# A change to a kernel

A Trainium2 kernel in Tile. Each change is traced through the code before it is run; then its result is given, and at the end why.

## The inputs

From the reference program:

~~~python
kernel_name = 'mk_conv_seq_d2_conv_nhwc64_633ae2'
~~~

The reference program's inputs, by name, type and shape:

~~~text
x: float32 [8, 128, 128, 64]
L0_conv_w_q: float32 [64, 8]
L0_conv_b_q: float32 [8]
L0_conv_w_k: float32 [64, 8]
L0_conv_b_k: float32 [8]
L0_conv_w_v: float32 [64, 64]
L0_conv_b_v: float32 [64]
L0_conv_gamma: float32 [1]
L1_conv_g1: float32 [64]
L1_conv_b1: float32 [64]
L1_conv_g2: float32 [64]
L1_conv_b2: float32 [64]
L1_conv_w_te: float32 [64, 128]
L1_conv_b_te: float32 [128]
L1_conv_w_fc: float32 [256, 256]
L1_conv_b_fc: float32 [256]
L1_conv_w_tp: float32 [128, 64]
L1_conv_b_tp: float32 [64]
L1_conv_w_fe: float32 [64, 128]
L1_conv_b_fe: float32 [128]
L1_conv_w_dw: float32 [3, 3, 1, 128]
L1_conv_b_dw: float32 [128]
L1_conv_w_fp: float32 [128, 64]
L1_conv_b_fp: float32 [64]
~~~

## The kernel

This version passes the check below.

~~~python
from contextlib import ExitStack
import numpy as np
import concourse.bass as bass
import concourse.tile as tile
from concourse import mybir
from concourse._compat import with_exitstack
from concourse.masks import make_identity
F32 = mybir.dt.float32
BF16 = mybir.dt.bfloat16
AF = mybir.ActivationFunctionType
ALU = mybir.AluOpType
AX = mybir.AxisListType
PSUM = bass.MemoryType.PSUM
DRAM = bass.MemoryType.DRAM
P = 128
C = 64
D8 = 8
HID = 128
R = 32
NBLK = P // R
NEG = -1.0e30
EPS = 1e-3
KWS = [0, 64] + list(range(1, 64))
NKW = len(KWS)
CH = 8
MLP_STEPS = 20
NORM_FROM = 20
def dft_tables():
    n = np.arange(P)
    kw = np.array(KWS)
    ang = 2.0 * np.pi * (np.outer(n, kw) % P) / P
    rw = np.stack([np.cos(ang), -np.sin(ang), -np.cos(ang)], axis=2).reshape(P, 3 * NKW)
    full = 2.0 * np.pi * (np.outer(n, n) % P) / P
    cos, sin = np.cos(full), np.sin(full)
    k = np.arange(64)
    back = 2.0 * np.pi * (np.outer(k, n) % P) / P
    re = 2.0 * np.cos(back) / P
    re[0] = 1.0 / P
    im = -2.0 * np.sin(back) / P
    im[0] = np.where(n % 2 == 0, 1.0, -1.0) / P
    idw = np.concatenate([re, im], axis=0)
    out = np.concatenate([rw, cos, sin, cos / P, sin / P, -sin / P, idw], axis=1)
    return np.ascontiguousarray(out.astype(np.float32))
TBL_W = 3 * NKW + 6 * P
def attention(tc, nc, x, w_q, b_q, w_k, b_k, w_v, b_v, gamma, x2):
    NB = x.shape[0]
    with ExitStack() as ctx:
        const = ctx.enter_context(tc.tile_pool(name="a_const", bufs=1))
        xpool = ctx.enter_context(tc.tile_pool(name="a_x", bufs=8))
        big = ctx.enter_context(tc.tile_pool(name="a_big", bufs=1))
        p2 = ctx.enter_context(tc.tile_pool(name="a_p2", bufs=2))
        p4 = ctx.enter_context(tc.tile_pool(name="a_p4", bufs=4))
        ps_e = ctx.enter_context(tc.tile_pool(name="a_pse", bufs=2, space=PSUM))
        ps_m = ctx.enter_context(tc.tile_pool(name="a_psm", bufs=4, space=PSUM))
        ident = const.tile([P, P], F32, tag="ident", name="ident")
        make_identity(nc, ident)
        identb = const.tile([P, P], BF16, tag="identb", name="identb")
        nc.vector.tensor_copy(identb, ident)
        negb = const.tile([P, P], BF16, tag="negb", name="negb")
        nc.vector.tensor_scalar_mul(negb, ident, NEG)
        wq = const.tile([P, 64], F32, tag="wq", name="wq")
        wk = const.tile([P, 64], F32, tag="wk", name="wk")
        bq = const.tile([P, 1], F32, tag="bq", name="bq")
        bk = const.tile([P, 1], F32, tag="bk", name="bk")
        wv = const.tile([P, 2, C + 1], F32, tag="wv", name="wv")
        bv = const.tile([P, 2, C + 1], F32, tag="bv", name="bv")
        gam = const.tile([P, 1], F32, tag="gam", name="gam")
        nc.gpsimd.memset(wq, 0.0)
        nc.gpsimd.memset(wk, 0.0)
        nc.gpsimd.memset(wv, 0.0)
        nc.gpsimd.memset(bv, 1.0)
        nc.gpsimd.memset(bq, 0.0)
        nc.gpsimd.memset(bk, 1.0)
        nc.sync.dma_start(out=gam, in_=gamma.unsqueeze(0).to_broadcast([P, 1]))
        for s in range(2):
            nc.sync.dma_start(out=wq[64 * s : 64 * s + 64, 32 * s : 32 * s + D8], in_=w_q)
            nc.sync.dma_start(out=wk[64 * s : 64 * s + 64, 32 * s : 32 * s + D8], in_=w_k)
            nc.sync.dma_start(out=wv[64 * s : 64 * s + 64, s, 0:C], in_=w_v)
            nc.sync.dma_start(out=bv[:, s, 0:C], in_=b_v.unsqueeze(0).to_broadcast([P, C]))
        for q in range(4):
            nc.sync.dma_start(out=bq[32 * q : 32 * q + D8, :], in_=b_q.unsqueeze(1))
            nc.sync.dma_start(out=bk[32 * q : 32 * q + D8, :], in_=b_k.unsqueeze(1))
        nc.vector.tensor_scalar_mul(wv, wv, gam)
        for s in range(2):
            nc.vector.tensor_scalar_mul(bv[:, s, 0:C], bv[:, s, 0:C], gam)
        wv2 = wv.rearrange("p s c -> p (s c)")
        bv2 = bv.rearrange("p s c -> p (s c)")
        def load(task):
            b, way, blk = task
            xb = xpool.tile([P, R, C], F32, tag="xb", name="xb")
            lo = blk * R
            if way == "H":
                nc.sync.dma_start(out=xb, in_=x[b, :, lo : lo + R, :])
            else:
                nc.sync.dma_start(out=xb, in_=x[b, lo : lo + R, :, :].rearrange("h w c -> w h c"))
            return xb
        class Block:
            pass
        def stage1(xb, mneg):
            s = Block()
            s.qt = p2.tile([P, 8, P], F32, tag="qt", name="qt")
            s.kt = p2.tile([P, 8, P], F32, tag="kt", name="kt")
            s.v = p2.tile([P, R, C + 1], F32, tag="v", name="v")
            xts = {}
            for ic in range(2):
                for g in range(2):
                    jc = 2 * g + ic
                    tp = ps_m.tile([P, 4, P], F32, tag="mm", name="tp")
                    for jj in range(4):
                        r = 2 * (4 * jc + jj)
                        nc.tensor.transpose(
                            tp[:, jj, :], xb[:, r : r + 2, :].rearrange("p s c -> p (s c)"), ident
                        )
                    xt = p4.tile([P, 4, P], F32, tag="xt", name="xt")
                    nc.vector.tensor_copy(xt, tp)
                    xts[g] = xt
                    yield s
                    vps = ps_e.tile([P, 2, 512], F32, tag="e", name="vps")
                    for jj in range(4):
                        o = (jj % 2) * 130
                        nc.tensor.matmul(
                            vps[:, jj // 2, o : o + 130], lhsT=xt[:, jj, :], rhs=wv2, start=True, stop=True
                        )
                    nc.vector.tensor_tensor(
                        s.v[:, 8 * jc : 8 * jc + 8, :].rearrange("p (a b s) c -> p a b (s c)", a=2, b=2),
                        vps[:, :, 0:260].rearrange("p a (b z) -> p a b z", b=2),
                        bv2.unsqueeze(1).unsqueeze(1).to_broadcast([P, 2, 2, 130]),
                        ALU.add,
                    )
                    yield s
                for w_, b_, t_ in ((wq, bq, s.qt), (wk, bk, s.kt)):
                    pq = ps_m.tile([P, 512], F32, tag="mm", name="pq")
                    for g in range(2):
                        nc.tensor.matmul(
                            pq[64 * g : 64 * g + 64, :],
                            lhsT=w_,
                            rhs=xts[g].rearrange("p j w -> p (j w)"),
                            start=True,
                            stop=True,
                        )
                    nc.scalar.activation(
                        t_[:, 4 * ic : 4 * ic + 4, :].rearrange("p i w -> p (i w)"), pq, AF.Identity, bias=b_
                    )
                yield s
            for q in range(4):
                e = ps_e.tile([P, 8, P], F32, tag="e", name="e1")
                rows = slice(32 * q, 32 * q + D8)
                for i in range(8):
                    nc.tensor.matmul(
                        e[:, i, :], lhsT=s.qt[rows, i, :], rhs=s.kt[rows, i, :], start=True, stop=True
                    )
                nc.vector.tensor_reduce(
                    mneg.rearrange("p (g i s) -> p g s i", g=2, s=2)[:, q // 2, q % 2, :],
                    e,
                    AX.X,
                    ALU.max,
                    negate=True,
                )
                yield s
            mt = ps_m.tile([R, P], F32, tag="mm", name="mt")
            nc.tensor.transpose(mt, mneg, ident)
            mts = p2.tile([R, P], F32, tag="mts", name="mts")
            nc.scalar.copy(mts, mt)
            for q in range(4):
                nc.scalar.dma_start(
                    out=s.qt[32 * q + D8 : 32 * q + D8 + 1, :, :],
                    in_=mts[16 * (q // 2) + q % 2 : 16 * (q // 2) + 16 : 2, :],
                )
            yield s
        def stage2(s, y, masked):
            yv = y.rearrange("p (g i s) c -> p g s i c", g=2, s=2)
            pend = []
            def values(q, att):
                for a in range(2):
                    yp = ps_m.tile([P, 4, C + 1], F32, tag="mm", name="yp")
                    for j in range(4):
                        i = 4 * a + j
                        r = 2 * (8 * (q // 2) + i) + q % 2
                        nc.tensor.matmul(yp[:, j, :], lhsT=att[:, i, :], rhs=s.v[:, r, :], start=True, stop=True)
                    nc.vector.tensor_copy(yv[:, q // 2, q % 2, 4 * a : 4 * a + 4, :], yp)
            for q in range(4):
                e = ps_e.tile([P, 8, P], F32, tag="e", name="e2")
                rows = slice(32 * q, 32 * q + D8 + 1)
                for a in range(2):
                    if masked:
                        nc.tensor.matmul(
                            e[:, 4 * a : 4 * a + 4, :],
                            lhsT=negb,
                            rhs=identb.unsqueeze(1).to_broadcast([P, 4, P]),
                            start=True,
                            stop=False,
                        )
                    for j in range(4):
                        i = 4 * a + j
                        nc.tensor.matmul(
                            e[:, i, :],
                            lhsT=s.kt[rows, i, :],
                            rhs=s.qt[rows, i, :],
                            start=not masked,
                            stop=j == 3 or not masked,
                        )
                att = p4.tile([P, 8, P], F32, tag="att", name="att", bufs=3)
                nc.scalar.activation(att, e, AF.Exp)
                if pend:
                    values(*pend.pop())
                pend.append((q, att))
                yield
            values(*pend.pop())
            yield
        tasks = [(b, way, blk) for b in range(NB) for way in "HW" for blk in range(NBLK)]
        loaded = {}
        state = {}
        img = {}
        def fetch(n):
            if n < len(tasks):
                loaded[n] = load(tasks[n])
        def begin(n):
            b, way, blk = tasks[n]
            if way == "H":
                if blk == 0:
                    o = img[b] = Block()
                    o.mh = p2.tile([P, P], F32, tag="mh", name="mh")
                    o.ah = p2.tile([P, P], F32, tag="ah", name="ah")
                    o.xs = []
                mneg = img[b].mh[:, blk * R : blk * R + R]
            else:
                mneg = p2.tile([P, R], F32, tag="mw", name="mw")
            xb = loaded.pop(n)
            for s in stage1(xb, mneg):
                state[n] = s
                s.mneg, s.xb = mneg, xb
                yield
        def end(n):
            b, way, blk = tasks[n]
            s = state.pop(n)
            o = img[b]
            if way == "H":
                if blk == 0:
                    o.yh = big.tile([P, P, C + 1], F32, tag="yh", name="yh")
                yield from stage2(s, o.yh[:, blk * R : blk * R + R, :], True)
                if blk == NBLK - 1:
                    o.mht = p2.tile([P, P], F32, tag="mht", name="mht")
                    o.dht = p2.tile([P, P], F32, tag="dht", name="dht")
                    for src, dst in ((o.mh, o.mht), (o.yh[:, :, C], o.dht)):
                        tp = ps_m.tile([P, P], F32, tag="mm", name="tpm")
                        nc.tensor.transpose(tp, src, ident)
                        nc.scalar.copy(dst, tp)
                yield
                return
            y = p2.tile([P, R, C + 1], F32, tag="yw", name="yw")
            yield from stage2(s, y, False)
            o.xs.append(s.xb)
            cols = slice(blk * R, blk * R + R)
            mh, mw, dh, dw = o.mht[:, cols], s.mneg, o.dht[:, cols], y[:, :, C]
            t = p2.tile([P, 5, R], F32, tag="tsm", name="tsm")
            nc.vector.tensor_tensor(t[:, 0, :], mh, mw, ALU.min)
            nc.vector.tensor_tensor(t[:, 1, :], t[:, 0, :], mh, ALU.subtract)
            nc.vector.tensor_tensor(t[:, 2, :], t[:, 0, :], mw, ALU.subtract)
            nc.scalar.activation(t[:, 1:3, :], t[:, 1:3, :], AF.Exp)
            nc.vector.tensor_tensor(t[:, 3, :], dh, t[:, 1, :], ALU.mult)
            nc.vector.tensor_tensor(t[:, 4, :], dw, t[:, 2, :], ALU.mult)
            nc.vector.tensor_tensor(t[:, 0, :], t[:, 3, :], t[:, 4, :], ALU.add)
            nc.vector.reciprocal(t[:, 0, :], t[:, 0, :])
            nc.vector.tensor_tensor(o.ah[:, cols], t[:, 1, :], t[:, 0, :], ALU.mult)
            nc.vector.tensor_tensor(t[:, 2, :], t[:, 2, :], t[:, 0, :], ALU.mult)
            nc.vector.tensor_tensor(
                y[:, :, 0:C], y[:, :, 0:C], t[:, 2, :].unsqueeze(2).to_broadcast([P, R, C]), ALU.mult
            )
            nc.gpsimd.tensor_tensor(s.xb, s.xb, y[:, :, 0:C], ALU.add)
            yield
            if blk == NBLK - 1:
                for c0 in range(0, C, 4):
                    tp = ps_m.tile([P, 4, P], F32, tag="mm", name="tpy")
                    for c in range(4):
                        nc.tensor.transpose(tp[:, c, :], o.yh[:, :, c0 + c], ident)
                    tm = p2.tile([P, 4, P], F32, tag="tm", name="tm")
                    nc.vector.tensor_tensor(
                        tm, tp, o.ah.unsqueeze(1).to_broadcast([P, 4, P]), ALU.mult
                    )
                    for k, xb in enumerate(o.xs):
                        xv = xb[:, :, c0 : c0 + 4].rearrange("p h c -> p c h")
                        nc.gpsimd.tensor_tensor(xv, xv, tm[:, :, k * R : k * R + R], ALU.add)
                    yield
                for k, xb in enumerate(o.xs):
                    nc.gpsimd.dma_start(out=x2[b][:, k * R : k * R + R, :], in_=xb)
                img.pop(b)
                yield
        for n in range(3):
            fetch(n)
        for _ in begin(0):
            pass
        for n in range(len(tasks)):
            fetch(n + 3)
            parts = [end(n)]
            if n + 1 < len(tasks):
                parts.insert(0, begin(n + 1))
            while parts:
                parts = [g for g in parts if next(g, StopIteration) is not StopIteration]
def mixer(tc, nc, x2, tbl, prm, out):
    NB = out.shape[0]
    (g1, b1, g2, b2, w_te, b_te, w_fc, b_fc, w_tp, b_tp, w_fe, b_fe, w_dw, b_dw, w_fp, b_fp) = prm
    HW = float(P * P)
    with ExitStack() as ctx:
        const = ctx.enter_context(tc.tile_pool(name="m_const", bufs=1))
        ps_f = ctx.enter_context(tc.tile_pool(name="m_psf", bufs=2, space=PSUM))
        ps_m = ctx.enter_context(tc.tile_pool(name="m_psm", bufs=4, space=PSUM))
        ident = const.tile([P, P], F32, tag="ident", name="m_ident")
        make_identity(nc, ident)
        tb = const.tile([P, TBL_W], F32, tag="tb", name="tb")
        nc.sync.dma_start(out=tb, in_=tbl)
        rw = tb[:, 0 : 3 * NKW]
        cos, sin, cosn, sinn, nsinn, idw = (
            tb[:, 3 * NKW + P * i : 3 * NKW + P * i + P] for i in range(6)
        )
        wplus = const.tile([P, 2 * HID], F32, tag="wplus", name="wplus")
        wminus = const.tile([P, 2 * HID], F32, tag="wminus", name="wminus")
        dc = const.tile([1, 2 * HID], F32, tag="dc", name="dc")
        bfc = const.tile([P, 2], F32, tag="bfc", name="bfc")
        wtp = const.tile([P, C], F32, tag="wtp", name="wtp")
        wtpn = const.tile([P, C], F32, tag="wtpn", name="wtpn")
        btp = const.tile([1, C], F32, tag="btp", name="btp")
        e0 = const.tile([1, P], F32, tag="e0", name="e0")
        wfe = const.tile([P, 2, HID], F32, tag="wfe", name="wfe")
        bfe = const.tile([P, 1], F32, tag="bfe", name="bfe")
        wdw = const.tile([P, 9], F32, tag="wdw", name="wdw")
        bdw = const.tile([P, 1], F32, tag="bdw", name="bdw")
        wfp = const.tile([P, C], F32, tag="wfp", name="wfp")
        bfp = const.tile([P, C], F32, tag="bfp", name="bfp")
        mhalf = const.tile([P, CH], F32, tag="mhalf", name="mhalf")
        nc.gpsimd.memset(mhalf, -0.5)
        with tc.tile_pool(name="m_prep", bufs=1) as prep:
            wte = prep.tile([C, HID], F32, tag="wte", name="wte")
            wfc = prep.tile([P, 2, 2 * HID], F32, tag="wfc", name="wfc")
            col = prep.tile([C, 4], F32, tag="col", name="col")
            bte = prep.tile([P, 1], F32, tag="bte", name="bte")
            bfe0 = prep.tile([P, 1], F32, tag="bfe0", name="bfe0")
            wfr = prep.tile([C, HID], F32, tag="wfr", name="wfr")
            nc.sync.dma_start(out=wte, in_=w_te)
            nc.sync.dma_start(out=wfc, in_=w_fc.rearrange("(s p) d -> p s d", p=P))
            for n, v in enumerate((g1, b1, g2, b2)):
                nc.sync.dma_start(out=col[:, n : n + 1], in_=v.unsqueeze(1))
            nc.sync.dma_start(out=bte, in_=b_te.unsqueeze(1))
            nc.sync.dma_start(out=bfe0, in_=b_fe.unsqueeze(1))
            nc.sync.dma_start(out=wfr, in_=w_fe)
            nc.sync.dma_start(out=bfc, in_=b_fc.rearrange("(s p) -> p s", p=P))
            nc.sync.dma_start(out=wtp, in_=w_tp)
            nc.sync.dma_start(out=btp, in_=b_tp.unsqueeze(0))
            nc.sync.dma_start(out=wdw, in_=w_dw.rearrange("a b o d -> d (a b o)"))
            nc.sync.dma_start(out=bdw, in_=b_dw.unsqueeze(1))
            nc.sync.dma_start(out=wfp, in_=w_fp)
            nc.sync.dma_start(out=bfp, in_=b_fp.unsqueeze(0).to_broadcast([P, C]))
            nc.gpsimd.memset(wfe, 0.0)
            for s in range(2):
                nc.sync.dma_start(out=wfe[64 * s : 64 * s + 64, s, :], in_=w_fe)
            g2c = prep.tile([P, 1], F32, tag="g2c", name="g2c")
            for s in range(2):
                nc.sync.dma_start(out=g2c[64 * s : 64 * s + 64, :], in_=g2.unsqueeze(1))
            nc.vector.tensor_scalar_mul(wfe, wfe, g2c)
            nc.gpsimd.memset(e0, 0.0)
            nc.gpsimd.memset(e0[:, 0:1], HW)
            nc.vector.tensor_scalar_mul(wtpn, wtp, -0.5)
            nc.vector.tensor_scalar_mul(wtp, wtp, 0.5)
            pv = ps_m.tile([P, 2], F32, tag="mm", name="pv")
            nc.tensor.matmul(pv[:, 0:1], lhsT=wte, rhs=col[:, 1:2], start=True, stop=True)
            nc.tensor.matmul(pv[:, 1:2], lhsT=wfr, rhs=col[:, 3:4], start=True, stop=True)
            u = prep.tile([P, 1], F32, tag="u", name="u")
            nc.vector.tensor_scalar(u, pv[:, 0:1], bte, HW, ALU.add, ALU.mult)
            nc.vector.tensor_scalar(bfe, pv[:, 1:2], bfe0, None, ALU.add)
            pd = ps_m.tile([1, 2 * HID], F32, tag="mm", name="pd")
            nc.tensor.matmul(pd, lhsT=u, rhs=wfc[:, 0, :], start=True, stop=True)
            nc.vector.tensor_copy(dc, pd)
            nc.vector.tensor_scalar_mul(wte, wte, col[:, 0:1])
            pt = ps_m.tile([P, C], F32, tag="mm", name="pt")
            nc.tensor.transpose(pt, wte, ident[0:C, 0:C])
            wtt = prep.tile([P, C], F32, tag="wtt", name="wtt")
            nc.vector.tensor_copy(wtt, pt)
            pw = ps_m.tile([P, 2 * HID], F32, tag="mm", name="pw")
            for s in range(2):
                nc.tensor.matmul(
                    pw[64 * s : 64 * s + 64, :], lhsT=wtt, rhs=wfc[:, s, :], start=True, stop=True
                )
            nc.vector.tensor_copy(wplus, pw)
            nc.vector.tensor_copy(wminus[0:64, :], pw[0:64, :])
            nc.vector.tensor_scalar_mul(wminus[64:128, :], pw[64:128, :], -1.0)
        xnp = ctx.enter_context(tc.tile_pool(name="m_xn", bufs=1))
        xp = ctx.enter_context(tc.tile_pool(name="m_x", bufs=2))
        big = ctx.enter_context(tc.tile_pool(name="m_big", bufs=1))
        p2 = ctx.enter_context(tc.tile_pool(name="m_p2", bufs=2))
        def norm(xo, xi, n):
            st = p2.tile([P, 3, CH], F32, tag="st", name="st", bufs=4)
            nc.vector.tensor_reduce(st[:, 0, 0:n], xi, AX.X, ALU.add)
            nc.vector.tensor_scalar_mul(st[:, 0, 0:n], st[:, 0, 0:n], 1.0 / C)
            nc.gpsimd.tensor_tensor(
                xo, xi, st[:, 0, 0:n].unsqueeze(2).to_broadcast([P, n, C]), ALU.subtract
            )
            sq = p2.tile([P, CH, C], F32, tag="sq", name="sq")
            nc.scalar.activation(sq[:, 0:n, :], xo, AF.Square)
            nc.vector.tensor_reduce(st[:, 1, 0:n], sq[:, 0:n, :], AX.X, ALU.add)
            nc.vector.tensor_scalar(st[:, 1, 0:n], st[:, 1, 0:n], 1.0 / C, EPS, ALU.mult, ALU.add)
            nc.gpsimd.tensor_tensor(st[:, 2, 0:n], st[:, 1, 0:n], mhalf[:, 0:n], ALU.pow)
            nc.gpsimd.tensor_tensor(
                xo, xo, st[:, 2, 0:n].unsqueeze(2).to_broadcast([P, n, C]), ALU.mult
            )
        images = {}
        def load_norm(b):
            xn = xnp.tile([P, P, C], F32, tag="xn", name="xn")
            nc.sync.dma_start(out=xn, in_=x2[b])
            images[b] = {"xn": xn}
            for h in range(0, P, CH):
                norm(xn[:, h : h + CH, :], xn[:, h : h + CH, :], CH)
                yield
        groups = [KWS[0:2]] + [KWS[k : k + 4] for k in range(2, NKW, 4)]
        halves = [groups[:9], groups[9:]]
        def fourier(b):
            im = images[b]
            xn = im["xn"]
            gt = big.tile([P, 2, 64, C], F32, tag="gt", name="gt")
            for half_groups in halves:
                place = {k: n for n, k in enumerate(k for g in half_groups for k in g)}
                nk = 3 * len(place)
                first = 3 * KWS.index(half_groups[0][0])
                at = big.tile([P, 34, 3, C], F32, tag="at", name="at")
                atv = at.rearrange("p k t c -> p (k t) c")
                for c0 in range(0, C, 4):
                    aps = ps_m.tile([P, 4, P], F32, tag="mm", name="aps")
                    for c in range(4):
                        nc.tensor.matmul(
                            aps[:, c, 0:nk], lhsT=xn[:, :, c0 + c], rhs=rw[:, first : first + nk],
                            start=True, stop=True,
                        )
                    dst = atv[:, 0:nk, c0 : c0 + 4].rearrange("p k c -> p c k")
                    if (c0 // 4) % 2:
                        nc.scalar.copy(dst, aps[:, :, 0:nk])
                    else:
                        nc.vector.tensor_copy(dst, aps[:, :, 0:nk])
                    if c0 % 16 == 12:
                        yield
                pend_fc, pend_tp = None, None
                for g in half_groups + [None, None]:
                    nxt = None
                    if g is not None:
                        fps = ps_m.tile([P, 4, P], F32, tag="mm", name="fps")
                        for n, k in enumerate(g):
                            a = at[:, place[k]]
                            nc.tensor.matmul(
                                fps[:, n, :], lhsT=a[:, 0:2, :].rearrange("p t c -> p (t c)"), rhs=cos,
                                start=True, stop=False,
                            )
                            nc.tensor.matmul(
                                fps[:, n, :], lhsT=a[:, 1:3, :].rearrange("p t c -> p (t c)"), rhs=sin,
                                start=False, stop=True,
                            )
                        f = p2.tile([P, 4, P], F32, tag="f", name="f")
                        nc.scalar.copy(f[:, 0 : len(g), :], fps[:, 0 : len(g), :])
                        nxt = (g, f)
                    tp_next = None
                    if pend_fc is not None:
                        gg, f = pend_fc
                        n = len(gg) * P
                        fv = f.rearrange("p k h -> p (k h)")[:, 0:n]
                        gs = []
                        for half in range(2):
                            ps = ps_f.tile([P, 2, 512], F32, tag="fc", name="fcps")
                            cols = slice(half * HID, half * HID + HID)
                            for sgn, w in enumerate((wplus, wminus)):
                                mean = gg[0] == 0
                                nc.tensor.matmul(
                                    ps[:, sgn, 0:n], lhsT=w[:, cols], rhs=fv, start=True, stop=not mean
                                )
                                if mean:
                                    nc.tensor.matmul(
                                        ps[:, sgn, 0:1], lhsT=dc[:, cols], rhs=ident[0:1, 0:1],
                                        start=False, stop=True,
                                    )
                            gl = p2.tile([P, 2, 512], F32, tag="gl%d" % half, name="gl")
                            nc.scalar.activation(
                                gl[:, :, 0:n], ps[:, :, 0:n], AF.Gelu, bias=bfc[:, half : half + 1]
                            )
                            nc.gpsimd.tensor_tensor(
                                gl[:, 0, 0:n], gl[:, 0, 0:n], gl[:, 1, 0:n],
                                ALU.add if half == 0 else ALU.subtract,
                            )
                            gs.append(gl)
                        tp_next = (gg, gs)
                    if pend_tp is not None:
                        gg, (gr, gi) = pend_tp
                        gps = ps_m.tile([P, 4, 2, C], F32, tag="mm", name="gps")
                        if gg[0] == 0:
                            nc.tensor.matmul(gps[:, 0, 0, :], lhsT=gr[:, 0, 0:P], rhs=wtp, start=True, stop=False)
                            nc.tensor.matmul(gps[:, 0, 0, :], lhsT=gi[:, 0, P : 2 * P], rhs=wtpn, start=False, stop=False)
                            nc.tensor.matmul(gps[:, 0, 0, :], lhsT=e0, rhs=btp, start=False, stop=True)
                            nc.tensor.matmul(gps[:, 0, 1, :], lhsT=gi[:, 0, 0:P], rhs=wtp, start=True, stop=False)
                            nc.tensor.matmul(gps[:, 0, 1, :], lhsT=gr[:, 0, P : 2 * P], rhs=wtp, start=False, stop=True)
                            k0, n = 0, 1
                        else:
                            k0, n = gg[0], len(gg)
                            for j in range(n):
                                for t, src in enumerate((gr, gi)):
                                    nc.tensor.matmul(
                                        gps[:, j, t, :], lhsT=src[:, 0, j * P : j * P + P], rhs=wtp,
                                        start=True, stop=True,
                                    )
                        nc.scalar.copy(
                            gt[:, :, k0 : k0 + n, :].rearrange("p t k c -> p k t c"), gps[:, 0:n, :, :]
                        )
                    pend_fc, pend_tp = nxt, tp_next
                    yield
            xs = im["x1"] = []
            for s in range(2):
                xt = xp.tile([P, 64, C], F32, tag="x1", name="x1")
                nc.sync.dma_start(out=xt, in_=x2[b][:, 64 * s : 64 * s + 64, :])
                xs.append(xt)
            for c0 in range(0, C, 4):
                yps = ps_m.tile([P, 4, P], F32, tag="mm", name="yps")
                for c in range(4):
                    gr, gi = gt[:, 0, :, c0 + c], gt[:, 1, :, c0 + c]
                    both = gt.rearrange("p t k c -> p (t k) c")[:, :, c0 + c]
                    nc.tensor.matmul(yps[:, c, :], lhsT=both, rhs=cosn, start=True, stop=False)
                    nc.tensor.matmul(yps[0:64, c, :], lhsT=gi, rhs=nsinn, start=False, stop=True)
                    nc.tensor.matmul(yps[64:128, c, :], lhsT=gr, rhs=sinn, start=False, stop=True)
                ys = p2.tile([P, 4, P], F32, tag="ys", name="ys")
                nc.scalar.copy(ys, yps)
                dps = ps_m.tile([P, 4, P], F32, tag="mm", name="dps")
                nc.tensor.matmul(
                    dps.rearrange("p c h -> p (c h)"), lhsT=idw, rhs=ys.rearrange("p c h -> p (c h)"),
                    start=True, stop=True,
                )
                for s in range(2):
                    xv = xs[s][:, :, c0 : c0 + 4].rearrange("p h c -> p c h")
                    nc.vector.tensor_tensor(xv, dps[:, :, 64 * s : 64 * s + 64], xv, ALU.add)
                yield
        def lines(xs, lo, hi):
            for s in range(2):
                a, z = max(lo, 64 * s), min(hi, 64 * s + 64)
                if a < z:
                    yield a - lo, xs[s][:, a - 64 * s : z - 64 * s, :]
        def mlp(b):
            xs = images.pop(b)["x1"]
            def expand(k, prev):
                xc = p2.tile([P, CH, C], F32, tag="xc", name="xc")
                (_, rows), = lines(xs, k * CH, k * CH + CH)
                norm(xc, rows, CH)
                tp = ps_m.tile([P, 4, P], F32, tag="mm", name="tpn")
                for j in range(4):
                    nc.tensor.transpose(
                        tp[:, j, :], xc[:, 2 * j : 2 * j + 2, :].rearrange("p s c -> p (s c)"), ident
                    )
                xt = p2.tile([P, 4, P], F32, tag="xtn", name="xtn")
                nc.scalar.copy(xt, tp)
                h2 = p2.tile([P, CH + 3, P + 2], F32, tag="h2", name="h2")
                nc.gpsimd.memset(h2[:, :, 0:1], 0.0)
                nc.gpsimd.memset(h2[:, :, P + 1 : P + 2], 0.0)
                if k == 0:
                    nc.gpsimd.memset(h2[:, 0:2, :], 0.0)
                else:
                    nc.scalar.copy(h2[:, 0:2, 1 : P + 1], prev[:, CH : CH + 2, 1 : P + 1])
                if k == P // CH - 1:
                    nc.gpsimd.memset(h2[:, CH + 2 : CH + 3, :], 0.0)
                for s in range(2):
                    hp = ps_m.tile([P, 4, P], F32, tag="mm", name="hp")
                    nc.tensor.matmul(
                        hp.rearrange("p j w -> p (j w)"), lhsT=wfe[:, s, :],
                        rhs=xt.rearrange("p j w -> p (j w)"), start=True, stop=True,
                    )
                    nc.scalar.activation(
                        h2[:, 2 : CH + 2, :].rearrange("p (j s) w -> p s j w", s=2)[:, s, :, 1 : P + 1],
                        hp, AF.Identity, bias=bfe,
                    )
                return h2
            def shrink(k, h2):
                last = k == P // CH - 1
                for i0, i1 in ([(1, CH)] if k == 0 else [(0, CH), (CH, CH + 1)] if last else [(0, CH)]):
                    n = i1 - i0
                    r0 = k * CH - 1 + i0
                    acc = p2.tile([P, CH, P], F32, tag="acc", name="acc")
                    av = acc[:, 0:n, :]
                    for t in range(9):
                        dy, dx = t // 3, t % 3
                        src = h2[:, i0 + dy : i1 + dy, dx : dx + P]
                        if t == 0:
                            nc.scalar.activation(av, src, AF.Identity, bias=bdw, scale=wdw[:, 0:1])
                        else:
                            nc.vector.scalar_tensor_tensor(
                                out=av, in0=src, scalar=wdw[:, t : t + 1], in1=av, op0=ALU.mult, op1=ALU.add
                            )
                    nc.scalar.activation(av, av, AF.Gelu)
                    op = ps_m.tile([P, CH, C], F32, tag="mm", name="op")
                    for i in range(n):
                        nc.tensor.matmul(op[:, i, :], lhsT=acc[:, i, :], rhs=wfp, start=True, stop=True)
                    ot = p2.tile([P, CH, C], F32, tag="ot", name="ot")
                    for o, rows in lines(xs, r0, r0 + n):
                        m = rows.shape[1]
                        nc.gpsimd.tensor_tensor(
                            ot[:, o : o + m, :], rows, bfp.unsqueeze(1).to_broadcast([P, m, C]), ALU.add
                        )
                    nc.vector.tensor_tensor(ot[:, 0:n, :], op[:, 0:n, :], ot[:, 0:n, :], ALU.add)
                    nc.sync.dma_start(
                        out=out[b, r0 : r0 + n, :, :].rearrange("h w c -> w h c"), in_=ot[:, 0:n, :]
                    )
            prev = expand(0, None)
            yield
            for k in range(P // CH):
                h2 = expand(k + 1, prev) if k + 1 < P // CH else None
                shrink(k, prev)
                prev = h2
                yield
        for _ in load_norm(0):
            pass
        for b in range(NB + 1):
            before = mlp(b - 1) if b > 0 else iter(())
            after = load_norm(b + 1) if b + 1 < NB else iter(())
            if b < NB:
                done = 0
                for i, _ in enumerate(fourier(b)):
                    if i * (P // CH + 1) >= done * MLP_STEPS:
                        next(before, None)
                        done += 1
                    if i >= NORM_FROM:
                        next(after, None)
            for rest in (before, after):
                for _ in rest:
                    pass
@with_exitstack
def attention_mixer_kernel(ctx: ExitStack, tc: tile.TileContext, x, w_q, b_q, w_k, b_k, w_v, b_v, gamma, *rest):
    nc = tc.nc
    *prm, tbl, out = rest
    NB = x.shape[0]
    dram = ctx.enter_context(tc.tile_pool(name="dram", bufs=1, space=DRAM))
    x2 = [dram.tile([P, P, C], F32, tag="x2_%d" % b, name="x2_%d" % b) for b in range(NB)]
    attention(tc, nc, x, w_q, b_q, w_k, b_k, w_v, b_v, gamma, x2)
    mixer(tc, nc, x2, tbl, prm, out)
_INS = [
    "x", "L0_conv_w_q", "L0_conv_b_q", "L0_conv_w_k", "L0_conv_b_k", "L0_conv_w_v", "L0_conv_b_v", "L0_conv_gamma",
    "L1_conv_g1", "L1_conv_b1", "L1_conv_g2", "L1_conv_b2", "L1_conv_w_te", "L1_conv_b_te", "L1_conv_w_fc",
    "L1_conv_b_fc", "L1_conv_w_tp", "L1_conv_b_tp", "L1_conv_w_fe", "L1_conv_b_fe", "L1_conv_w_dw", "L1_conv_b_dw",
    "L1_conv_w_fp", "L1_conv_b_fp",
]
def build(inputs):
    import concourse.bacc as bacc
    nc = bacc.Bacc("TRN2", target_bir_lowering=False, num_devices=1)
    arrays, args = {}, []
    named = [(n, inputs[n]) for n in _INS] + [("dft", dft_tables())]
    for name, a in named:
        a = np.ascontiguousarray(a)
        arrays[f"in_{name}_dram"] = a
        args.append(nc.dram_tensor(f"in_{name}_dram", a.shape, mybir.dt.from_np(a.dtype), kind="ExternalInput").ap())
    args.append(nc.dram_tensor("out_0_dram", inputs["x"].shape, F32, kind="ExternalOutput").ap())
    with tile.TileContext(nc) as tc:
        attention_mixer_kernel(tc, *args)
    return nc, arrays
def kernel(**inputs):
    from concourse.bass_utils import run_bass_kernel_spmd
    nc, arrays = build(inputs)
    r = run_bass_kernel_spmd(nc, [arrays], core_ids=[0])
    return r.results[0]["out_0_dram"]
~~~

## The check

Each version is built for the chip and then run in the instruction-level simulator with its race detector on. The run must end, and the outputs must be finite and agree with the reference within bounds. A version can fail by a data race, a semaphore race, a deadlock, NaN or inf, wrong values, a read of memory that it has not written, or a refusal by the build. The simulator fills memory that was never written with NaN and refuses most reads of bytes that still belong to an earlier tile. Tile gives a tile its slot at its first write; tiles of one tag take their slots in the order in which the code first writes them, while other ready work may be reordered; a deadlock over slots is found when the kernel is built.

## Change 1, to the kernel above

~~~diff
--- before.py
+++ after.py
@@ -23,7 +23,7 @@
 KWS = [0, 64] + list(range(1, 64))
 NKW = len(KWS)
 CH = 8
-MLP_STEPS = 20
+MLP_STEPS = 28
 NORM_FROM = 20
 def dft_tables():
     n = np.arange(P)
@@ -510,25 +510,35 @@
                 xt = xp.tile([P, 64, C], F32, tag="x1", name="x1")
                 nc.sync.dma_start(out=xt, in_=x2[b][:, 64 * s : 64 * s + 64, :])
                 xs.append(xt)
-            for c0 in range(0, C, 4):
-                yps = ps_m.tile([P, 4, P], F32, tag="mm", name="yps")
-                for c in range(4):
-                    gr, gi = gt[:, 0, :, c0 + c], gt[:, 1, :, c0 + c]
-                    both = gt.rearrange("p t k c -> p (t k) c")[:, :, c0 + c]
-                    nc.tensor.matmul(yps[:, c, :], lhsT=both, rhs=cosn, start=True, stop=False)
-                    nc.tensor.matmul(yps[0:64, c, :], lhsT=gi, rhs=nsinn, start=False, stop=True)
-                    nc.tensor.matmul(yps[64:128, c, :], lhsT=gr, rhs=sinn, start=False, stop=True)
-                ys = p2.tile([P, 4, P], F32, tag="ys", name="ys")
-                nc.scalar.copy(ys, yps)
-                dps = ps_m.tile([P, 4, P], F32, tag="mm", name="dps")
-                nc.tensor.matmul(
-                    dps.rearrange("p c h -> p (c h)"), lhsT=idw, rhs=ys.rearrange("p c h -> p (c h)"),
-                    start=True, stop=True,
-                )
-                for s in range(2):
-                    xv = xs[s][:, :, c0 : c0 + 4].rearrange("p h c -> p c h")
-                    nc.vector.tensor_tensor(xv, dps[:, :, 64 * s : 64 * s + 64], xv, ALU.add)
+            ahead = None
+            for c0 in list(range(0, C, 4)) + [None]:
+                nxt = None
+                if c0 is not None:
+                    nxt = (c0, inverse_h(gt, c0))
+                if ahead is not None:
+                    inverse_w(xs, *ahead)
+                ahead = nxt
                 yield
+        def inverse_h(gt, c0):
+            yps = ps_m.tile([P, 4, P], F32, tag="mm", name="yps")
+            for c in range(4):
+                gr, gi = gt[:, 0, :, c0 + c], gt[:, 1, :, c0 + c]
+                both = gt.rearrange("p t k c -> p (t k) c")[:, :, c0 + c]
+                nc.tensor.matmul(yps[:, c, :], lhsT=both, rhs=cosn, start=True, stop=False)
+                nc.tensor.matmul(yps[0:64, c, :], lhsT=gi, rhs=nsinn, start=False, stop=True)
+                nc.tensor.matmul(yps[64:128, c, :], lhsT=gr, rhs=sinn, start=False, stop=True)
+            ys = p2.tile([P, 4, P], F32, tag="ys", name="ys", bufs=3)
+            nc.scalar.copy(ys, yps)
+            return ys
+        def inverse_w(xs, c0, ys):
+            dps = ps_m.tile([P, 4, P], F32, tag="mm", name="dps")
+            nc.tensor.matmul(
+                dps.rearrange("p c h -> p (c h)"), lhsT=idw, rhs=ys.rearrange("p c h -> p (c h)"),
+                start=True, stop=True,
+            )
+            for s in range(2):
+                xv = xs[s][:, :, c0 : c0 + 4].rearrange("p h c -> p c h")
+                nc.vector.tensor_tensor(xv, dps[:, :, 64 * s : 64 * s + 64], xv, ALU.add)
         def lines(xs, lo, hi):
             for s in range(2):
                 a, z = max(lo, 64 * s), min(hi, 64 * s + 64)
~~~

### Trace

1. The diff, in order.
   - `MLP_STEPS` goes from 20 to 28. It sets how often `next(before, None)` runs, so it moves when `mlp(b-1)` is emitted against `fourier(b)`. Among the tags it touches are `x1`, `xc`, `st`, `sq`, `h2`, `mm`.
   - The inverse loop of `fourier` becomes a one-deep software pipeline over `list(range(0, C, 4)) + [None]`.
   - `inverse_h` holds the three matmuls per channel and the copy into `ys`. Tag `ys` takes `bufs=3` in place of the pool's 2.
   - `inverse_w` holds the `idw` matmul into `dps` and the two adds into `xs`.

2. Count the yields of `fourier`, because the pacing rests on them. `KWS` has 65 entries, so `groups` has 1 + 16 = 17 lists, split 9 and 8. Each half yields at c0 = 12, 28, 44, 60, which is 4 times, then once per entry of `half_groups + [None, None]`, which is 11 and 10 times. That gives 15 + 14 = 29 yields, indices 0 to 28. The inverse loop now gives 17 yields instead of 16, indices 29 to 45.

3. Does the slower pacing let `mlp(b-1)` read its `x1` tiles after `fourier(b)` has taken their slots? Tag `x1` has `bufs=2`, and both slots belong to image b-1 until its last reader. The new tiles are first written by `nc.sync.dma_start(out=xt, ...)` in the segment that ends at yield 29. `mlp` yields once after `expand(0, None)` and 16 times in the k loop, so 17 calls emit all its work.
   - The test is `i * 17 >= done * 28`. At i = 0 call 1 runs. At i = 1, 17 < 28 gives none; at i = 2, 34 >= 28 gives call 2.
   - A middle trip: with done = 8 the test needs 224, met at i = 14 (238), so call 9 runs there.
   - Call 17 has done = 16 and needs 448. At i = 26 the product is 442, too small; at i = 27 it is 459, so it runs.
   
   The final `shrink(15, ...)` with its reads of `rows` is therefore emitted after yield 27, two segments before the new `x1` writes. With 20 the same call came at i = 19. The margin shrinks, yet the order holds.

4. Is `mlp` now interleaved with `load_norm(b+1)` where it was not before? `NORM_FROM` is 20, so `after` runs from i = 20 to 35, and `mlp` runs until i = 27. Both call `norm`, sharing `st` (4 slots) and `sq` (2 slots). Each `norm` call is emitted whole, with no yield inside, and its `st` and `sq` are dead when it returns. Rotation is therefore in emission order, and each slot waits only for readers emitted earlier.

   The data sets differ: `load_norm` writes `xn`, and `mlp` reads `x1` and writes `xc`. The `xn` slot was last read by the second half's `aps` matmuls, yields 15 to 18, ahead of i = 20.

5. Does the `sync` queue close a cycle now that the `xn` load stands among the output stores of `mlp`? The `xn` load waits for the second half's `aps` matmuls. The stores wait for `ot`, which waits for `shrink`. The `x1` loads wait for `mlp` readers emitted at i = 27 or sooner. Every one of these waits points to work that is earlier in the code, so no loop of waits can form.

6. Run the new inverse loop by hand.
   - Trip c0 = 0: `inverse_h(gt, 0)` writes `ys` slot 0; `ahead` is None; then `ahead = (0, ys0)`.
   - Trip c0 = 4: `ys` slot 1 is written, then `inverse_w(xs, 0, ys0)`.
   - Trip c0 = 12: slot 0 comes round again; `ys0` was consumed on trip 4.
   - Trip c0 = 60: writes the sixteenth `ys` and consumes channel group 56.
   - Trip None: `nxt` is None, so `inverse_w(xs, 60, ...)` runs and all 16 groups are covered.
   
   The tuple `(c0, ys)` unpacks as `inverse_w(xs, c0, ys)`, so each `ys` meets its own c0. At most two `ys` are live, under three slots.

7. Do the two helpers exist when called? They are defined in `mixer` after `fourier`, but `fourier` is a generator first advanced by the loop at the end of `mixer`. By then both names are bound. `cosn`, `nsinn`, `sinn`, `idw`, `ps_m`, `p2` are closure names of `mixer`, and `gt` is passed in.

8. PSUM: `m_psf` holds 2 × 2 banks and `m_psm` 4 × 1, which is 8. The first-write order becomes yps0, yps1, dps0, yps2, dps1. Each `yps` ends with its `ys` copy, and each `dps` with its two adds, both within one segment. In code order no `mm` tile is held across a yield.

   Accumulation in `yps` is as the page on PSUM of the Trainium skill requires: the `cosn` matmul with `start=True` covers all 128 partitions of column block c, then the two half-partition matmuls add onto set bits. Group c + 1 clears the bank's bits only after group c is complete, and data stays.

9. Space per partition, with the extra 2048 bytes for `ys`: constants about 10,464; `xn` 32,768; `x1` 32,768; `gt` 32,768; `at` 26,112; `p2` pool 63,040 (of which `ys` 6,144). The total is about 197,920 bytes. The SBUF page of the Trainium skill gives roughly 208 KiB usable, 212,992 bytes, so about 15,000 stay free.

10. Is `x1` of image b complete before `mlp(b)` reads it? `enumerate(fourier(b))` is run to exhaustion, including the None trip, and `mlp(b)` is created at the next b. `images.pop(b)["x1"]` thus finds both tiles with all sixteen adds emitted. For b = NB no `fourier` runs and the trailing loop drains `mlp`. `gt` for the next image is written after the last `inverse_h` in code order.

11. Operands: the moved calls keep engines and shapes. The copy is PSUM to SBUF on ScalarE, and the add has one PSUM input on VectorE. Nothing on GpSimd touches PSUM.

12. Weighing: the riskiest new access is the `x1` reload at segment 29 against `mlp(b-1)`'s last reads. The line `if i * (P // CH + 1) >= done * MLP_STEPS` closes it, placing call 17 at i = 27. The pipelined `ys` is closed by `bufs=3` and the trailing `None`. No fault was found, so the forecast is that the version passes.

Verdict before the run: it passes the check (chance of passing: 95 in 100).

### Result

The version passed the check.

## Why change 1 passed

A near version deadlocked:

~~~text
DeadlockException: Deadlock detected!
Tile x1_19060 (needed by I-19061, InstDMACopy from kernel.py::511) is waiting for a slot of tag 'x1' (without tag= or offset=, a tile's tag is its name) of pool 'm_x' (bufs=2); all of that tag's slots are held by x1_17137, x1_19058.
Tile xn_20601 (needed by I-20602, InstDMACopy from kernel.py::407) is waiting for a slot of tag 'xn' (without tag= or offset=, a tile's tag is its name) of pool 'm_xn' (bufs=1); all of that tag's slots are held by xn_18532.
[cut]
~~~

From that version to this one (the hunks that bear on the fault; one other is left out):

~~~diff
--- before.py
+++ after.py
@@ -24,5 +24,5 @@
 NKW = len(KWS)
 CH = 8
-MLP_STEPS = 36
+MLP_STEPS = 28
 NORM_FROM = 20
 def dft_tables():
~~~

The riskiest place is the reload of tag `x1` (`bufs=2`) in `fourier(b)`, while `mlp(b-1)` still has reads of the old pair to emit. The rule comes from the code and the message: a slot frees only after the last access of its tile, here a read, so a new tile written earlier in code order than that read can block for ever when the read itself waits behind it; other ready work may be reordered.

`fourier` yields 15 + 14 = 29 times (indices 0 to 28), so the `x1` loads stand in segment 29. `mlp` needs 17 calls, and `if i * (P // CH + 1) >= done * MLP_STEPS:` places the last one. With `MLP_STEPS = 28` it needs 448, met at i = 27 (459), so every old read precedes the loads.

With 36 it needs 576, met at i = 34. By i = 28 (476) only 14 calls have run, and the last three follow the loads. The first old tile is free by then: its last read is row 63 in `shrink(8, ...)`, call 10. The message fits: `x1_19060` waits while `x1_17137` (likely the old second tile) and `x1_19058` (likely the new first) hold the slots. The `xn_20601` wait is likely downstream. The last value that keeps every old read ahead of the loads is 29 (16 × 29 = 464); not run.

On a chip. No chip run of this version is shown, and a pass in the simulator leaves that open.

The trace in hindsight. Step 3 decided it: its counts of 17 calls and i = 27, with the 29 yields of step 2, recount correctly and are the margin that the near version lost. One phrase there is false: "both slots belong to image b-1 until its last reader". The slots free singly; the first goes after `shrink(8, ...)` in call 10, and the message shows a later tile already in one slot. The conclusion stands, since the second tile is read until call 17. Step 9's sums recount to 197,920 bytes with padding. The pass settles the doubts on the `ys` pipeline, the `sync` queue and space, for the checker. No step rested on left-out lines.

To carry over. When a pacing constant between interleaved generators changes, compute the trip at which the last read of a rotating tile is emitted and compare it with the segment that first writes its successor in that tag.
